# A change to a kernel

A Trainium2 kernel in Tile for eight cores. Each change is traced through the code before it is run; then its result is given, and at the end why.

## The inputs

From the reference program:

~~~python
kernel_name = 'mk_decoder_postln_d1_seqx_r2_e2dfc6'
~~~

The reference program's inputs, by name, type and shape, before any split over the cores:

~~~text
x: bfloat16 [2, 2048, 512]
ctx_1024: bfloat16 [2, 77, 512]
mask_Bx1x1xS2_ff0: bfloat16 [2, 1, 1, 77]
L0_attn_Wqkv: bfloat16 [1536, 512]
L0_attn_Wout: bfloat16 [512, 512]
L0_attn_bout: bfloat16 [512]
L0_xattn_Wq: bfloat16 [512, 512]
L0_xattn_bq: bfloat16 [512]
L0_xattn_Wk: bfloat16 [512, 512]
L0_xattn_bk: bfloat16 [512]
L0_xattn_Wv: bfloat16 [512, 512]
L0_xattn_bv: bfloat16 [512]
L0_xattn_Wo: bfloat16 [512, 512]
L0_xattn_bo: bfloat16 [512]
L0_ffn_w1: bfloat16 [8, 512, 256]
L0_ffn_b1: bfloat16 [8, 256]
L0_ffn_w2: bfloat16 [8, 256, 512]
L0_ffn_b2: bfloat16 [8, 512]
L0_ffn_centroids: bfloat16 [8, 512]
L0_ffn_w_route: bfloat16 [8, 512]
~~~

## The kernel

This version passes the check below.

~~~python
import concourse.bass as bass
from concourse import mybir
FP = mybir.dt.float32
BF = mybir.dt.bfloat16
AF = mybir.ActivationFunctionType
ALU = mybir.AluOpType
AX = mybir.AxisListType
GROUPS = [list(range(8))]
SCALE = 32.0 ** -0.5
EPS = 1e-5
NR = 4
def input_shard_spec():
    return {
        "x": ("hbm", None, None),
        "ctx_1024": ("hbm", None, None),
        "mask_Bx1x1xS2_ff0": ("hbm", None, None, None),
    }
def kernel(tc, ins, outs):
    nc = tc.nc
    out = outs[0]
    x = ins["x"]
    hg = nc.sync.partition_id() // 2
    bat_pe = nc.tensor.partition_id() % 2
    with (
        tc.tile_pool(name="w", bufs=1) as wp,
        tc.tile_pool(name="ld", bufs=2) as ld,
        tc.tile_pool(name="pt", bufs=5) as ptp,
        tc.tile_pool(name="wk", bufs=2) as wk,
        tc.tile_pool(name="dr", bufs=1, space=bass.MemoryType.DRAM) as dr,
        tc.tile_pool(name="sps", bufs=2, space=bass.MemoryType.PSUM) as sps,
        tc.tile_pool(name="ops", bufs=1, space=bass.MemoryType.PSUM) as ops,
        tc.tile_pool(name="qps", bufs=1, space=bass.MemoryType.PSUM) as qps,
        tc.tile_pool(name="mps", bufs=2, space=bass.MemoryType.PSUM) as mps,
    ):
        def misc(shape, dt=FP):
            return mps.tile(shape, dt, name="m", tag="m")
        def qbank(shape, dt=FP):
            return qps.tile(shape, dt, name="q", tag="q")
        xin = [ld.tile([128, 4, 512], BF, name="xin") for r in range(NR)]
        xr = x.rearrange("o (r i p) d -> p (o r) i d", p=128, i=4)
        nc.scalar.dma_start(out=xin[0][:], in_=xr[:, 0, :, :])
        wqkv = wp.tile([128, 3, 512], BF, name="wqkv")
        wr_ = ins["L0_attn_Wqkv"].rearrange("(s c) d -> c s d", s=3)
        nc.sync.dma_start(out=wqkv[:], in_=wr_[bass.ds(hg * 128, 128), :, :])
        nc.sync.dma_start(out=xin[1][:], in_=xr[:, 1, :, :])
        wout = wp.tile([128, 4, 512], BF, name="wout")
        nc.sync.dma_start(out=wout[:], in_=ins["L0_attn_Wout"].rearrange("(k p) n -> p k n", p=128))
        ctx = wp.tile([128, 512], BF, name="ctx")
        nc.sync.dma_start(out=ctx[:77], in_=ins["ctx_1024"].rearrange("b k d -> (b k) d"))
        mrow = wp.tile([1, 77], BF, name="mrow")
        nc.sync.dma_start(out=mrow[:], in_=ins["mask_Bx1x1xS2_ff0"].rearrange("b o u k -> (b o u) k"))
        brow = wp.tile([24, 128], BF, name="brow")
        nc.sync.dma_start(out=brow[0:4], in_=ins["L0_xattn_bq"].rearrange("(g p) -> g p", p=128))
        nc.sync.dma_start(out=brow[4:8], in_=ins["L0_xattn_bk"].rearrange("(g p) -> g p", p=128))
        nc.sync.dma_start(out=brow[8:24], in_=ins["L0_ffn_b1"].rearrange("e (f p) -> (e f) p", p=128))
        for r in range(2, NR):
            nc.sync.dma_start(out=xin[r][:], in_=xr[:, r, :, :])
        wmat = {}
        for n in ("Wk", "Wv", "Wq", "Wo"):
            wmat[n] = wp.tile([128, 4, 512], BF, name="x" + n)
            nc.sync.dma_start(out=wmat[n][:], in_=ins["L0_xattn_" + n].rearrange("(k p) n -> p k n", p=128))
        bcr = wp.tile([128, 3, 512], BF, name="bcr")
        for i, n in enumerate(("L0_attn_bout", "L0_xattn_bv", "L0_xattn_bo")):
            nc.sync.dma_start(out=bcr[:, i, :], in_=ins[n].rearrange("(o d) -> o d", o=1).to_broadcast([128, 512]))
        xres = wp.tile([128, NR, 512], BF, name="xres")
        xsrc = x.rearrange("b (r j t) d -> t (b r) j d", r=NR, j=4)
        nc.sync.dma_start(out=xres[:], in_=xsrc[:, :, bass.ds(hg, 1), :])
        b2 = wp.tile([8, 512], BF, name="b2")
        nc.sync.dma_start(out=b2[:], in_=ins["L0_ffn_b2"][:, :])
        cr = wp.tile([8, 2, 512], BF, name="cr")
        nc.sync.dma_start(out=cr[:, 0, :], in_=ins["L0_ffn_centroids"][:, :])
        nc.sync.dma_start(out=cr[:, 1, :], in_=ins["L0_ffn_w_route"][:, :])
        w1 = wp.tile([128, 8, 4, 256], BF, name="w1")
        w2 = wp.tile([128, 8, 2, 512], BF, name="w2")
        for e in range(0, 8, 2):
            nc.sync.dma_start(out=w1[:, e:e + 2], in_=ins["L0_ffn_w1"][e:e + 2].rearrange("e (k p) h -> p e k h", p=128))
        for e in range(0, 8, 4):
            nc.sync.dma_start(out=w2[:, e:e + 4], in_=ins["L0_ffn_w2"][e:e + 4].rearrange("e (k p) d -> p e k d", p=128))
        ident = wp.tile([128, 128], BF, name="ident")
        tri = wp.tile([128, 128], BF, name="tri")
        mhalf = wp.tile([128, 1], FP, name="mhalf")
        nc.vector.memset(ident[:], 1.0)
        nc.vector.memset(tri[:], 1.0)
        nc.gpsimd.affine_select(ident[:], ident[:], pattern=[[1, 128]], compare_op=ALU.is_equal, fill=0.0, base=0, channel_multiplier=-1)
        nc.gpsimd.affine_select(tri[:], tri[:], pattern=[[1, 128]], compare_op=ALU.is_ge, fill=0.0, base=0, channel_multiplier=-1)
        qblk = [wp.tile([128, 4, 4, 128], BF, name=f"qblk{i}") for i in range(2)]
        nc.vector.memset(qblk[0][:], 0.0)
        nc.gpsimd.memset(mhalf[:], -0.5)
        nc.gpsimd.memset(qblk[1][:], 0.0)
        def transpose_to(dst, srcs, bank, eng=None):
            p, m = srcs[0].shape[0], srcs[0].shape[-1]
            ps = bank([128, len(srcs), 128], BF)
            for i, s in enumerate(srcs):
                nc.tensor.transpose(ps[:m, i, :p], s, ident[:p, :p])
            (eng or nc.vector.tensor_copy)(dst, ps[:m, :, :p])
        wT = wp.tile([128, 3, 4, 128], BF, name="wT")
        kT, vN = [], []
        def qkv(r):
            bank = misc if r == 0 else qbank
            xT = ld.tile([128, 4, 512], BF, name="xT")
            for i in range(4):
                transpose_to(xT[:, :, 128 * i:128 * i + 128], [xin[r][:, i, 128 * k:128 * k + 128] for k in range(4)],
                             (misc, qbank)[i % 2] if r == 0 else qbank, nc.scalar.copy if r == 0 and i % 2 else None)
            if r == 0:
                for s in range(3):
                    transpose_to(wT[:, s], [wqkv[:, s, 128 * k:128 * k + 128] for k in range(4)],
                                 (misc, qbank)[s % 2], nc.scalar.copy if s % 2 else None)
            ps = bank([128, 512])
            for k in range(4):
                nc.tensor.matmul(ps[:], wT[:, 1, k, :], xT[:, k, :], start=k == 0, stop=k == 3)
            t = wp.tile([128, 512], BF, name=f"k_{r}")
            nc.vector.tensor_copy(t[:], ps[:])
            kT.append(t)
            ps = (misc if r == 0 else qbank)([128, 512])
            for k in range(4):
                nc.tensor.matmul(ps[:], wT[:, 0, k, :], xT[:, k, :], start=k == 0, stop=k == 3)
            if r == 0:
                src = ps
            else:
                src = ld.tile([128, 512], BF, name="qtmp", bufs=1)
                nc.vector.tensor_copy(src[:], ps[:])
            for h in range(4):
                cp = nc.scalar.copy if r == 0 and h % 2 else nc.vector.tensor_copy
                cp(qblk[r % 2][32 * h:32 * h + 32, :, h, :], src[32 * h:32 * h + 32].rearrange("p (t q) -> p t q", t=4))
            ps = qbank([128, 4, 128])
            for i in range(4):
                for k in range(4):
                    nc.tensor.matmul(ps[:, i, :], xT[:, k, 128 * i:128 * i + 128], wT[:, 2, k, :], start=k == 0, stop=k == 3)
            t = wp.tile([128, 4, 4, 33], BF, name=f"v_{r}")
            nc.gpsimd.memset(t[:, :, :, 32:33], 1.0)
            nc.vector.tensor_copy(t[:, :, :, 0:32], ps[:].rearrange("p i (h d) -> p i h d", h=4))
            vN.append(t)
        aT = [wp.tile([128, 4, 2, 128], BF, name=f"aT{r}") for r in range(NR)]
        recv = [wp.tile([128, 8, 128], BF, name=f"recv{r}") for r in range(NR)]
        fin = [wp.tile([128, 512], BF, name=f"fin{r}") for r in range(NR)]
        every = [dr.tile([8, 128, 512], BF, name=f"every{r}") for r in range(NR)]
        def attn_round(r):
            units = []
            for qb in (2 * r, 2 * r + 1):
                blk = [(2 * qb + 1, 1), (2 * qb, 1), (2 * qb, 0)] + [(kt, t) for kt in range(2 * qb) for t in range(2)]
                units += [(qb, kt, t, n == 0, n == len(blk) - 1) for n, (kt, t) in enumerate(blk)]
            O = None
            for n in range(0, len(units), 2):
                S = sps.tile([128, 2, 4, 128], FP, name="S", tag="S")
                Pt = ptp.tile([128, 2, 4, 128], BF, name="P")
                for u, (qb, kt, t, first, last) in enumerate(units[n:n + 2]):
                    nc.tensor.matmul(S[:, u].rearrange("p h q -> p (h q)"), kT[kt // 4][:, 128 * (kt % 4):128 * (kt % 4) + 128],
                                     qblk[r % 2][:, 2 * (qb % 2) + t].rearrange("p h q -> p (h q)"), start=True, stop=True)
                nc.scalar.activation(Pt[:], S[:], AF.Exp, scale=SCALE)
                for u, (qb, kt, t, first, last) in enumerate(units[n:n + 2]):
                    if kt == 2 * qb + t:
                        nc.gpsimd.tensor_tensor(Pt[:, u], Pt[:, u], tri[:, None, :].to_broadcast([128, 4, 128]), ALU.mult)
                for u, (qb, kt, t, first, last) in enumerate(units[n:n + 2]):
                    if first:
                        O = ops.tile([128, 2, 4, 33], FP, name="O")
                    for h in range(4):
                        nc.tensor.matmul(O[:, t, h, :], Pt[:, u, h, :], vN[kt // 4][:, kt % 4, h, :],
                                         start=first and h == 0, stop=last, skip_group_check=True)
                    if last:
                        rc = wk.tile([128, 2, 4], FP, name="rc")
                        nc.vector.reciprocal(rc[:], O[:, :, :, 32])
                        an = wk.tile([128, 2, 4, 32], BF, name="an")
                        nc.vector.tensor_tensor(an[:], O[:, :, :, 0:32], rc[:, :, :, None].to_broadcast([128, 2, 4, 32]), ALU.mult)
                        ps = qbank([128, 2, 128], BF)
                        for w in range(2):
                            nc.tensor.transpose(ps[:, w, :], an[:, w].rearrange("p h d -> p (h d)"), ident[:])
                        j0 = 2 * (qb % 2)
                        nc.vector.tensor_copy(aT[r][:, j0:j0 + 2], ps[:, :, None, :].to_broadcast([128, 2, 2, 128]))
        kxb = wp.tile([128, 4, 4, 77], BF, name="kxb")
        vx = wp.tile([128, 16, 33], BF, name="vx")
        mb = wp.tile([128, 1], FP, name="mb")
        bcol = wp.tile([128, 24], FP, name="bcol")
        woutT = wp.tile([128, 4, 512], BF, name="woutT")
        wrT = wp.tile([128, 4, 16], BF, name="wrT")
        identf = wp.tile([1, 1], FP, name="identf")
        def prep():
            nc.gpsimd.memset(kxb[:], 0.0)
            nc.gpsimd.memset(identf[:], 1.0)
            for k in range(4):
                transpose_to(woutT[:, k, :].rearrange("p (a b) -> p a b", a=4), [wout[:, o, 128 * k:128 * k + 128] for o in range(4)], misc)
            ps = misc([128, 24], BF)
            nc.tensor.transpose(ps[:], brow[:], ident[:24, :24])
            nc.vector.tensor_copy(bcol[:], ps[:])
            ctxT = wk.tile([128, 4, 77], BF, name="ctxT", bufs=1)
            transpose_to(ctxT[:], [ctx[:77, 128 * k:128 * k + 128] for k in range(4)], misc)
            ps = misc([128, 4, 77])
            for g in range(4):
                for k in range(4):
                    nc.tensor.matmul(ps[:, g, :], wmat["Wk"][:, k, 128 * g:128 * g + 128], ctxT[:, k], start=k == 0, stop=k == 3)
            for q in range(4):
                rows = slice(32 * q, 32 * q + 32)
                nc.vector.tensor_tensor(kxb[rows, :, q, :], ps[rows], bcol[rows, 4:8, None].to_broadcast([32, 4, 77]), ALU.add)
            ps = misc([128, 512])
            for k in range(4):
                nc.tensor.matmul(ps[:77], ctxT[:, k, :], wmat["Wv"][:, k, :], start=k == 0, stop=k == 3)
            nc.gpsimd.memset(vx[:, :, 32:33], 1.0)
            nc.vector.tensor_tensor(vx[:77, :, 0:32], ps[:77].rearrange("p (h d) -> p h d", h=16),
                                    bcr[:77, 1].rearrange("p (h d) -> p h d", h=16), ALU.add)
            ms = wk.tile([1, 77], FP, name="ms")
            mm = wk.tile([1, 1], FP, name="mm")
            nc.vector.tensor_scalar(ms[:], mrow[:], -1e9, None, ALU.mult)
            nc.vector.tensor_reduce(mm[:], ms[:], AX.X, ALU.max)
            ms2 = wk.tile([1, 77], FP, name="ms2")
            nc.vector.tensor_scalar(ms2[:], ms[:], mm[:], None, ALU.subtract)
            ps = misc([128, 1])
            nc.tensor.transpose(ps[:77, :], ms2[:], identf[:1, :1])
            nc.vector.tensor_copy(mb[:77], ps[:77])
            crn = wk.tile([8, 2, 512], BF, name="crn", bufs=1)
            sq = wk.tile([8, 512], FP, name="sq", bufs=1)
            ss = wk.tile([8, 1], FP, name="ss")
            nc.vector.tensor_tensor(sq[:], cr[:, 0, :], cr[:, 0, :], ALU.mult)
            nc.vector.tensor_reduce(ss[:], sq[:], AX.X, ALU.add)
            nc.vector.tensor_scalar(ss[:], ss[:], 1e-24, None, ALU.max)
            ci = wk.tile([8, 1], FP, name="ci")
            nc.gpsimd.tensor_tensor(ci[:], ss[:], mhalf[:8], ALU.pow)
            nc.vector.tensor_scalar(crn[:, 0, :], cr[:, 0, :], ci[:], None, ALU.mult)
            nc.vector.tensor_copy(crn[:, 1, :], cr[:, 1, :])
            ps = misc([128, 4, 2, 8], BF)
            for k in range(4):
                for u in range(2):
                    nc.tensor.transpose(ps[:, k, u, :], crn[:, u, 128 * k:128 * k + 128], ident[:8, :8])
            nc.vector.tensor_copy(wrT[:], ps[:].rearrange("p k u e -> p k (u e)"))
        def layernorm(y, st, *dsts):
            bs = wk.tile([128, 6], FP, name="bs")
            nc.vector.bn_stats(bs[:], y)
            nc.vector.bn_aggr(st[:, 0:2], bs[:])
            ve = wk.tile([128, 1], FP, name="ve")
            nc.vector.tensor_scalar(ve[:], st[:, 1:2], EPS, None, ALU.add)
            nc.gpsimd.tensor_tensor(st[:, 2:3], ve[:], mhalf[:], ALU.pow)
            for dst in dsts:
                nc.vector.tensor_scalar(dst, y, st[:, 0:1], st[:, 2:3], ALU.subtract, ALU.mult)
        def post_a(r):
            R = recv[r][:].rearrange("p (g b) t -> p g b t", b=2)
            xrb = wk.tile([128, 512], FP, name="xrb")
            nc.gpsimd.tensor_tensor(xrb[:], xres[:, r], bcr[:, 0], ALU.add)
            ps = misc([128, 512])
            for g in range(4):
                nc.tensor.matmul(ps[:], R[:, g, bass.ds(bat_pe, 1), :].rearrange("p o t -> p (o t)"), woutT[:, g, :], start=g == 0, stop=g == 3)
            y = wk.tile([128, 512], FP, name="y")
            nc.vector.tensor_tensor(y[:], ps[:], xrb[:], ALU.add)
            x1 = wk.tile([128, 512], BF, name="x1")
            x1b = y
            st = wk.tile([128, 4], FP, name="st")
            layernorm(y[:], st, x1[:], x1b[:])
            x1T = wk.tile([128, 4, 128], BF, name="x1T")
            transpose_to(x1T[:], [x1[:, 128 * k:128 * k + 128] for k in range(4)], misc)
            nc.gpsimd.tensor_tensor(x1b[:], x1b[:], bcr[:, 2], ALU.add)
            ps = misc([128, 4, 128])
            for g in range(4):
                for k in range(4):
                    nc.tensor.matmul(ps[:, g, :], wmat["Wq"][:, k, 128 * g:128 * g + 128], x1T[:, k, :], start=k == 0, stop=k == 3)
            qx = wk.tile([128, 4, 128], BF, name="qx")
            nc.vector.tensor_tensor(qx[:], ps[:], bcol[:, 0:4, None].to_broadcast([128, 4, 128]), ALU.add)
            ax = wk.tile([128, 4, 4, 32], BF, name="ax")
            Px = wk.tile([128, 4, 4, 128], BF, name="Px")
            for g in range(4):
                S = misc([128, 4, 128])
                for q in range(4):
                    nc.tensor.matmul(S[:77, q, :], kxb[:, g, q, :], qx[:, g, :], start=True, stop=True)
                nc.scalar.activation(Px[:77, g], S[:77], AF.Exp, bias=mb[:77, 0:1], scale=SCALE)
            for gp in range(2):
                O = misc([128, 2, 4, 33])
                for gg in range(2):
                    for q in range(4):
                        g = 2 * gp + gg
                        nc.tensor.matmul(O[:, gg, q, :], Px[:77, g, q, :], vx[:77, 4 * g + q, :], start=True, stop=True)
                rx = wk.tile([128, 2, 4], FP, name="rx")
                nc.vector.reciprocal(rx[:], O[:, :, :, 32])
                nc.vector.tensor_tensor(ax[:, 2 * gp:2 * gp + 2], O[:, :, :, 0:32], rx[:, :, :, None].to_broadcast([128, 2, 4, 32]), ALU.mult)
            axT = wk.tile([128, 4, 128], BF, name="axT")
            transpose_to(axT[:], [ax[:, g].rearrange("p q d -> p (q d)") for g in range(4)], misc)
            ps = misc([128, 512])
            for g in range(4):
                nc.tensor.matmul(ps[:], axT[:, g, :], wmat["Wo"][:, g, :], start=g == 0, stop=g == 3)
            y = wk.tile([128, 512], FP, name="y2", bufs=NR)
            nc.vector.tensor_tensor(y[:], ps[:], x1b[:], ALU.add)
            x2 = wk.tile([128, 512], BF, name="x2")
            x2f = y
            st = wk.tile([128, 4], FP, name="st")
            layernorm(y[:], st, x2[:], x2f[:])
            x2T = wk.tile([128, 4, 128], BF, name="x2T", bufs=NR)
            transpose_to(x2T[:], [x2[:, 128 * k:128 * k + 128] for k in range(4)], misc)
            x2l = wk.tile([128, 512], BF, name="x2l", bufs=1)
            nc.gpsimd.tensor_tensor(x2l[:], x2f[:], x2[:], ALU.subtract)
            x2lT = wk.tile([128, 4, 128], BF, name="x2lT", bufs=1)
            transpose_to(x2lT[:], [x2l[:, 128 * k:128 * k + 128] for k in range(4)], misc)
            ps = misc([128, 16])
            for n, t in enumerate((x2T, x2lT)):
                for k in range(4):
                    nc.tensor.matmul(ps[:], t[:, k, :], wrT[:, k, :], start=n + k == 0, stop=n + k == 4)
            rt = wk.tile([128, 16], FP, name="rt")
            nc.vector.tensor_copy(rt[:], ps[:])
            n2 = wk.tile([128, 2], FP, name="n2")
            nc.vector.tensor_scalar(n2[:, 0:1], st[:, 1:2], st[:, 2:3], st[:, 2:3], ALU.mult, ALU.mult)
            nc.vector.tensor_scalar(n2[:, 0:1], n2[:, 0:1], 512.0, 1e-24, ALU.mult, ALU.max)
            nc.gpsimd.tensor_tensor(n2[:, 1:2], n2[:, 0:1], mhalf[:], ALU.pow)
            lg = wk.tile([128, 8], FP, name="lg")
            nc.vector.scalar_tensor_tensor(lg[:], rt[:, 0:8], n2[:, 1:2], rt[:, 8:16], ALU.mult, ALU.add)
            mx = wk.tile([128, 8], FP, name="mx")
            nc.vector.max(mx[:], lg[:])
            nm = wk.tile([128, 1], FP, name="nm")
            nc.vector.tensor_scalar(nm[:], mx[:, 0:1], -1.0, None, ALU.mult)
            ex = wk.tile([128, 8], FP, name="ex")
            nc.scalar.activation(ex[:], lg[:], AF.Exp, bias=nm[:])
            gt = wk.tile([128, 8], FP, name="gt")
            gs = wk.tile([128, 2], FP, name="gs")
            nc.vector.scalar_tensor_tensor(gt[:], lg[:], mx[:, 1:2], ex[:], ALU.is_ge, ALU.mult, accum_out=gs[:, 0:1])
            nc.vector.reciprocal(gs[:, 1:2], gs[:, 0:1])
            gb = wk.tile([128, 8], BF, name="gb")
            nc.vector.tensor_scalar(gb[:], gt[:], gs[:, 1:2], None, ALU.mult)
            ps = misc([8, 128], BF)
            nc.tensor.transpose(ps[:], gb[:], ident[:])
            gT = wk.tile([8, 128], BF, name="gT", bufs=NR)
            nc.vector.tensor_copy(gT[:], ps[:])
            G = wk.tile([128, 8, 128], BF, name="G", bufs=NR)
            for i in range(2):
                ps = misc([128, 4, 128])
                for e in range(4):
                    nc.tensor.matmul(ps[:, e, :], gb[:, 4 * i + e:4 * i + e + 1].to_broadcast([128, 128]), ident[:], start=True, stop=True)
                nc.vector.tensor_copy(G[:, 4 * i:4 * i + 4, :], ps[:])
            return x2f, x2T, gT, G
        def moe(r, x2f, x2T, gT, G):
            hs = []
            for i in range(2):
                ps = sps.tile([128, 8, 128], FP, name="S", tag="S")
                h = wk.tile([128, 8, 128], BF, name=f"h{i}")
                for t in range(8):
                    e, hf = 4 * i + t // 2, t % 2
                    for k in range(4):
                        nc.tensor.matmul(ps[:, t, :], w1[:, e, k, 128 * hf:128 * hf + 128], x2T[:, k, :], start=k == 0, stop=k == 3)
                for t in range(8):
                    nc.scalar.activation(h[:, t], ps[:, t], AF.Gelu, bias=bcol[:, 8 + 8 * i + t:9 + 8 * i + t])
                    if t % 4 == 3:
                        sl = h[:, t - 3:t + 1, :].rearrange("p (e f) t -> p e f t", f=2)
                        e = 4 * i + t // 4 * 2
                        nc.vector.tensor_tensor(sl, sl, G[:, e:e + 2, None, :].to_broadcast([128, 2, 2, 128]), ALU.mult)
                hs.append(h)
            ps = misc([128, 512])
            nc.tensor.matmul(ps[:], gT[:], b2[:], start=True, stop=False)
            for i in range(2):
                for t in range(8):
                    e, hf = 4 * i + t // 2, t % 2
                    nc.tensor.matmul(ps[:], hs[i][:, t, :], w2[:, e, hf, :], start=False, stop=(i == 1 and t == 7))
            y = wk.tile([128, 512], FP, name="y")
            nc.vector.tensor_tensor(y[:], ps[:], x2f[:], ALU.add)
            st = wk.tile([128, 4], FP, name="st")
            layernorm(y[:], st, fin[r][:])
        with tc.collective(replica_groups=GROUPS, shared_outs=[t[:] for t in recv + every], sems=2 * NR) as cc:
            def exchange(r):
                inc = cc.remote_dma_broadcast_einops(recv[r][:], aT[r][:].rearrange("p j b t -> p (j b) t"),
                                                     remote_sem=cc.sems[r], rearrange="R p S t -> S p R t")
                cc.wait_inc(cc.sems[r], inc, acquire=[recv[r][:]])
            def gather(r):
                inc = cc.remote_dma_broadcast_einops(every[r][:], fin[r][:], remote_sem=cc.sems[NR + r], repeat="R p f -> S R p f")
                cc.wait_inc(cc.sems[NR + r], inc, acquire=[every[r][:]])
                for b in range(2):
                    dst = out[b, 512 * r:512 * r + 512, :].rearrange("(c t) d -> c t d", c=4)
                    src = every[r][:].rearrange("(j b) t d -> j b t d", b=2)
                    nc.sync.dma_start(out=dst, in_=src[:, b])
            for r in range(NR):
                qkv(r)
                attn_round(r)
                exchange(r)
            prep()
            mids = [post_a(r) for r in range(NR)]
            for r in range(NR):
                moe(r, *mids[r])
                gather(r)
~~~

## The check

Each version is built for the chip and then run in the instruction-level simulator with its race detector on. The run must end, and the outputs must be finite and agree with the reference within bounds. A version can fail by a data race, a semaphore race, a deadlock, NaN or inf, wrong values, a read of memory that it has not written, or a refusal by the build. The simulator fills memory that was never written with NaN and refuses most reads of bytes that still belong to an earlier tile. Tile gives a tile its slot at its first write; tiles of one tag take their slots in the order in which the code first writes them, while other ready work may be reordered; a deadlock over slots is found when the kernel is built.

## Change 1, to the kernel above

~~~diff
--- before.py
+++ after.py
@@ -1,3 +1,4 @@
+import math
 import concourse.bass as bass
 from concourse import mybir
 FP = mybir.dt.float32
@@ -15,6 +16,36 @@
         "ctx_1024": ("hbm", None, None),
         "mask_Bx1x1xS2_ff0": ("hbm", None, None, None),
     }
+class Plan:
+    def __init__(self):
+        self.t = 0.0
+        self.act_t = 0.0
+        self.table = "exp"
+        self.s_free = [0.0, 0.0]
+        self.m_free = [0.0, 0.0]
+    def act(self, ready, dur, table=None):
+        if table and table != self.table:
+            self.act_t += 1283
+            self.table = table
+        self.act_t = max(self.act_t, ready) + dur
+        return self.act_t
+    def run(self, gens):
+        live = [[prio, g, next(g)] for prio, g in gens]
+        while live:
+            best = None
+            for item in live:
+                ready = item[2][0]() if callable(item[2][0]) else item[2][0]
+                if ready is None:
+                    continue
+                key = (max(ready, self.t), item[0])
+                if best is None or key < best[0]:
+                    best = (key, item)
+            (at, _), item = best
+            self.t = at + item[2][1]
+            try:
+                item[2] = item[1].send(self.t)
+            except StopIteration:
+                live.remove(item)
 def kernel(tc, ins, outs):
     nc = tc.nc
     out = outs[0]
@@ -86,6 +117,8 @@
         qblk = [wp.tile([128, 4, 4, 128], BF, name=f"qblk{i}") for i in range(2)]
         nc.vector.memset(qblk[0][:], 0.0)
         nc.gpsimd.memset(mhalf[:], -0.5)
+        euler = wp.tile([128, 1], FP, name="euler")
+        nc.gpsimd.memset(euler[:], math.e)
         nc.gpsimd.memset(qblk[1][:], 0.0)
         def transpose_to(dst, srcs, bank, eng=None):
             p, m = srcs[0].shape[0], srcs[0].shape[-1]
@@ -95,41 +128,60 @@
             (eng or nc.vector.tensor_copy)(dst, ps[:m, :, :p])
         wT = wp.tile([128, 3, 4, 128], BF, name="wT")
         kT, vN = [], []
+        plan = Plan()
+        known = {}
+        def m_slot():
+            return plan.m_free[0]
+        def m_done(t):
+            plan.m_free.pop(0)
+            plan.m_free.append(t)
         def qkv(r):
-            bank = misc if r == 0 else qbank
+            first = r == 0
             xT = ld.tile([128, 4, 512], BF, name="xT")
+            t = 0.0
             for i in range(4):
+                t = yield (t if not first else 0, 264)
                 transpose_to(xT[:, :, 128 * i:128 * i + 128], [xin[r][:, i, 128 * k:128 * k + 128] for k in range(4)],
-                             (misc, qbank)[i % 2] if r == 0 else qbank, nc.scalar.copy if r == 0 and i % 2 else None)
-            if r == 0:
+                             (misc, qbank)[i % 2] if first else qbank, nc.scalar.copy if first and i % 2 else None)
+                t += 700
+            if first:
                 for s in range(3):
+                    yield (0, 264)
                     transpose_to(wT[:, s], [wqkv[:, s, 128 * k:128 * k + 128] for k in range(4)],
                                  (misc, qbank)[s % 2], nc.scalar.copy if s % 2 else None)
-            ps = bank([128, 512])
+            t = yield (t, 1052)
+            ps = (misc if first else qbank)([128, 512])
             for k in range(4):
                 nc.tensor.matmul(ps[:], wT[:, 1, k, :], xT[:, k, :], start=k == 0, stop=k == 3)
-            t = wp.tile([128, 512], BF, name=f"k_{r}")
-            nc.vector.tensor_copy(t[:], ps[:])
-            kT.append(t)
-            ps = (misc if r == 0 else qbank)([128, 512])
+            kt = wp.tile([128, 512], BF, name=f"k_{r}")
+            nc.vector.tensor_copy(kt[:], ps[:])
+            kT.append(kt)
+            t = yield (t if first else t + 900, 1052)
+            ps = (misc if first else qbank)([128, 512])
             for k in range(4):
                 nc.tensor.matmul(ps[:], wT[:, 0, k, :], xT[:, k, :], start=k == 0, stop=k == 3)
-            if r == 0:
+            if first:
                 src = ps
             else:
                 src = ld.tile([128, 512], BF, name="qtmp", bufs=1)
                 nc.vector.tensor_copy(src[:], ps[:])
             for h in range(4):
-                cp = nc.scalar.copy if r == 0 and h % 2 else nc.vector.tensor_copy
+                cp = nc.scalar.copy if first and h % 2 else nc.vector.tensor_copy
                 cp(qblk[r % 2][32 * h:32 * h + 32, :, h, :], src[32 * h:32 * h + 32].rearrange("p (t q) -> p t q", t=4))
+            known["qk", r] = t + 2000
+            t = yield (t if first else t + 900, 1056)
             ps = qbank([128, 4, 128])
             for i in range(4):
                 for k in range(4):
                     nc.tensor.matmul(ps[:, i, :], xT[:, k, 128 * i:128 * i + 128], wT[:, 2, k, :], start=k == 0, stop=k == 3)
-            t = wp.tile([128, 4, 4, 33], BF, name=f"v_{r}")
-            nc.gpsimd.memset(t[:, :, :, 32:33], 1.0)
-            nc.vector.tensor_copy(t[:, :, :, 0:32], ps[:].rearrange("p i (h d) -> p i h d", h=4))
-            vN.append(t)
+            v = wp.tile([128, 4, 4, 33], BF, name=f"v_{r}")
+            nc.gpsimd.memset(v[:, :, :, 32:33], 1.0)
+            known["last"] = nc.vector.tensor_copy(v[:, :, :, 0:32], ps[:].rearrange("p i (h d) -> p i h d", h=4))
+            vN.append(v)
+            known["v", r] = t + 1200
+        def qkv_all(rounds):
+            for r in rounds:
+                yield from qkv(r)
         aT = [wp.tile([128, 4, 2, 128], BF, name=f"aT{r}") for r in range(NR)]
         recv = [wp.tile([128, 8, 128], BF, name=f"recv{r}") for r in range(NR)]
         fin = [wp.tile([128, 512], BF, name=f"fin{r}") for r in range(NR)]
@@ -139,20 +191,29 @@
             for qb in (2 * r, 2 * r + 1):
                 blk = [(2 * qb + 1, 1), (2 * qb, 1), (2 * qb, 0)] + [(kt, t) for kt in range(2 * qb) for t in range(2)]
                 units += [(qb, kt, t, n == 0, n == len(blk) - 1) for n, (kt, t) in enumerate(blk)]
-            O = None
-            for n in range(0, len(units), 2):
+            state = {"o_free": 0.0}
+            def scores(n, end):
                 S = sps.tile([128, 2, 4, 128], FP, name="S", tag="S")
                 Pt = ptp.tile([128, 2, 4, 128], BF, name="P")
                 for u, (qb, kt, t, first, last) in enumerate(units[n:n + 2]):
                     nc.tensor.matmul(S[:, u].rearrange("p h q -> p (h q)"), kT[kt // 4][:, 128 * (kt % 4):128 * (kt % 4) + 128],
                                      qblk[r % 2][:, 2 * (qb % 2) + t].rearrange("p h q -> p (h q)"), start=True, stop=True)
                 nc.scalar.activation(Pt[:], S[:], AF.Exp, scale=SCALE)
+                done = plan.act(end + 150, 910, "exp")
+                plan.s_free.pop(0)
+                plan.s_free.append(done + 60)
+                ready = done + 100
                 for u, (qb, kt, t, first, last) in enumerate(units[n:n + 2]):
                     if kt == 2 * qb + t:
-                        nc.gpsimd.tensor_tensor(Pt[:, u], Pt[:, u], tri[:, None, :].to_broadcast([128, 4, 128]), ALU.mult)
+                        nc.vector.tensor_tensor(Pt[:, u], Pt[:, u], tri[:, None, :].to_broadcast([128, 4, 128]), ALU.mult)
+                        ready += 500
+                return Pt, ready
+            def values(n, Pt, ready):
                 for u, (qb, kt, t, first, last) in enumerate(units[n:n + 2]):
                     if first:
-                        O = ops.tile([128, 2, 4, 33], FP, name="O")
+                        state["O"] = ops.tile([128, 2, 4, 33], FP, name="O", tag="O")
+                    O = state["O"]
+                    end = yield (max(ready, known["v", r], state["o_free"] if first else 0), 100)
                     for h in range(4):
                         nc.tensor.matmul(O[:, t, h, :], Pt[:, u, h, :], vN[kt // 4][:, kt % 4, h, :],
                                          start=first and h == 0, stop=last, skip_group_check=True)
@@ -161,11 +222,37 @@
                         nc.vector.reciprocal(rc[:], O[:, :, :, 32])
                         an = wk.tile([128, 2, 4, 32], BF, name="an")
                         nc.vector.tensor_tensor(an[:], O[:, :, :, 0:32], rc[:, :, :, None].to_broadcast([128, 2, 4, 32]), ALU.mult)
-                        ps = qbank([128, 2, 128], BF)
-                        for w in range(2):
-                            nc.tensor.transpose(ps[:, w, :], an[:, w].rearrange("p h d -> p (h d)"), ident[:])
-                        j0 = 2 * (qb % 2)
-                        nc.vector.tensor_copy(aT[r][:, j0:j0 + 2], ps[:, :, None, :].to_broadcast([128, 2, 2, 128]))
+                        state["o_free"] = end + 900
+                        state["out"] = (qb, an, end + 1000)
+            def output(qb, an, ready):
+                end = yield (lambda: max(ready, m_slot()), 132)
+                ps = misc([128, 2, 128], BF)
+                for w in range(2):
+                    nc.tensor.transpose(ps[:, w, :], an[:, w].rearrange("p h d -> p (h d)"), ident[:])
+                j0 = 2 * (qb % 2)
+                nc.vector.tensor_copy(aT[r][:, j0:j0 + 2], ps[:, :, None, :].to_broadcast([128, 2, 2, 128]))
+                m_done(end + 700)
+                known["aT", r] = end + 700
+            pend = []
+            wait = 0
+            for n in range(0, len(units), 2):
+                end = yield (lambda: max(known["qk", r], plan.s_free[0]) if ("qk", r) in known else None, 526)
+                pend.append((n, *scores(n, end)))
+                if len(pend) > 2:
+                    yield from values(*pend.pop(0))
+                if "out" in state:
+                    wait += 1
+                    if wait > 1:
+                        yield from output(*state.pop("out"))
+                        wait = 0
+            for p in pend:
+                yield from values(*p)
+            yield from output(*state.pop("out"))
+        def attn_all():
+            for r in range(NR):
+                yield from attn_round(r)
+                exchange(r)
+                known["recv", r] = known["aT", r] + 3000
         kxb = wp.tile([128, 4, 4, 77], BF, name="kxb")
         vx = wp.tile([128, 16, 33], BF, name="vx")
         mb = wp.tile([128, 1], FP, name="mb")
@@ -176,13 +263,31 @@
         def prep():
             nc.gpsimd.memset(kxb[:], 0.0)
             nc.gpsimd.memset(identf[:], 1.0)
+            nc.gpsimd.memset(vx[:, :, 32:33], 1.0)
+            def late():
+                return known.get(("v", 0))
             for k in range(4):
+                t = yield (lambda: late() and max(late(), m_slot()), 264)
                 transpose_to(woutT[:, k, :].rearrange("p (a b) -> p a b", a=4), [wout[:, o, 128 * k:128 * k + 128] for o in range(4)], misc)
+                m_done(t + 700)
+            t = yield (lambda: max(12000, m_slot()), 300)
+            with tc.issue_after(known["last"].ins):
+                ms = wk.tile([1, 77], FP, name="ms")
+                mm = wk.tile([1, 1], FP, name="mm")
+                nc.vector.tensor_scalar(ms[:], mrow[:], -1e9, None, ALU.mult)
+                nc.vector.tensor_reduce(mm[:], ms[:], AX.X, ALU.max)
+                ms2 = wk.tile([1, 77], FP, name="ms2")
+                nc.vector.tensor_scalar(ms2[:], ms[:], mm[:], None, ALU.subtract)
             ps = misc([128, 24], BF)
             nc.tensor.transpose(ps[:], brow[:], ident[:24, :24])
             nc.vector.tensor_copy(bcol[:], ps[:])
+            m_done(t + 600)
+            t = yield (lambda: max(15000, m_slot()), 160)
             ctxT = wk.tile([128, 4, 77], BF, name="ctxT", bufs=1)
             transpose_to(ctxT[:], [ctx[:77, 128 * k:128 * k + 128] for k in range(4)], misc)
+            m_done(t + 700)
+            tc_ = t + 800
+            t = yield (lambda: max(tc_, m_slot()), 640)
             ps = misc([128, 4, 77])
             for g in range(4):
                 for k in range(4):
@@ -190,36 +295,39 @@
             for q in range(4):
                 rows = slice(32 * q, 32 * q + 32)
                 nc.vector.tensor_tensor(kxb[rows, :, q, :], ps[rows], bcol[rows, 4:8, None].to_broadcast([32, 4, 77]), ALU.add)
+            m_done(t + 2200)
+            t = yield (lambda: max(tc_, m_slot()), 1052)
             ps = misc([128, 512])
             for k in range(4):
                 nc.tensor.matmul(ps[:77], ctxT[:, k, :], wmat["Wv"][:, k, :], start=k == 0, stop=k == 3)
-            nc.gpsimd.memset(vx[:, :, 32:33], 1.0)
             nc.vector.tensor_tensor(vx[:77, :, 0:32], ps[:77].rearrange("p (h d) -> p h d", h=16),
                                     bcr[:77, 1].rearrange("p (h d) -> p h d", h=16), ALU.add)
-            ms = wk.tile([1, 77], FP, name="ms")
-            mm = wk.tile([1, 1], FP, name="mm")
-            nc.vector.tensor_scalar(ms[:], mrow[:], -1e9, None, ALU.mult)
-            nc.vector.tensor_reduce(mm[:], ms[:], AX.X, ALU.max)
-            ms2 = wk.tile([1, 77], FP, name="ms2")
-            nc.vector.tensor_scalar(ms2[:], ms[:], mm[:], None, ALU.subtract)
+            m_done(t + 1200)
+            t = yield (m_slot, 200)
             ps = misc([128, 1])
             nc.tensor.transpose(ps[:77, :], ms2[:], identf[:1, :1])
             nc.vector.tensor_copy(mb[:77], ps[:77])
+            m_done(t + 500)
             crn = wk.tile([8, 2, 512], BF, name="crn", bufs=1)
             sq = wk.tile([8, 512], FP, name="sq", bufs=1)
             ss = wk.tile([8, 1], FP, name="ss")
-            nc.vector.tensor_tensor(sq[:], cr[:, 0, :], cr[:, 0, :], ALU.mult)
-            nc.vector.tensor_reduce(ss[:], sq[:], AX.X, ALU.add)
-            nc.vector.tensor_scalar(ss[:], ss[:], 1e-24, None, ALU.max)
             ci = wk.tile([8, 1], FP, name="ci")
-            nc.gpsimd.tensor_tensor(ci[:], ss[:], mhalf[:8], ALU.pow)
-            nc.vector.tensor_scalar(crn[:, 0, :], cr[:, 0, :], ci[:], None, ALU.mult)
-            nc.vector.tensor_copy(crn[:, 1, :], cr[:, 1, :])
+            with tc.issue_after(known["last"].ins):
+                nc.vector.tensor_tensor(sq[:], cr[:, 0, :], cr[:, 0, :], ALU.mult)
+                nc.vector.tensor_reduce(ss[:], sq[:], AX.X, ALU.add)
+                nc.vector.tensor_scalar(ss[:], ss[:], 1e-24, None, ALU.max)
+                nc.gpsimd.tensor_tensor(ci[:], ss[:], mhalf[:8], ALU.pow)
+                nc.vector.tensor_scalar(crn[:, 0, :], cr[:, 0, :], ci[:], None, ALU.mult)
+                nc.vector.tensor_copy(crn[:, 1, :], cr[:, 1, :])
+            tc2 = t + 4000
+            t = yield (lambda: max(tc2, m_slot()), 300)
             ps = misc([128, 4, 2, 8], BF)
             for k in range(4):
                 for u in range(2):
                     nc.tensor.transpose(ps[:, k, u, :], crn[:, u, 128 * k:128 * k + 128], ident[:8, :8])
             nc.vector.tensor_copy(wrT[:], ps[:].rearrange("p k u e -> p k (u e)"))
+            m_done(t + 500)
+            known["prep"] = t
         def layernorm(y, st, *dsts):
             bs = wk.tile([128, 6], FP, name="bs")
             nc.vector.bn_stats(bs[:], y)
@@ -230,9 +338,12 @@
             for dst in dsts:
                 nc.vector.tensor_scalar(dst, y, st[:, 0:1], st[:, 2:3], ALU.subtract, ALU.mult)
         def post_a(r):
+            def at(t):
+                return lambda: max(t, m_slot())
             R = recv[r][:].rearrange("p (g b) t -> p g b t", b=2)
             xrb = wk.tile([128, 512], FP, name="xrb")
             nc.gpsimd.tensor_tensor(xrb[:], xres[:, r], bcr[:, 0], ALU.add)
+            t = yield (lambda: max(known["recv", r], m_slot()) if ("recv", r) in known and "prep" in known else None, 1052)
             ps = misc([128, 512])
             for g in range(4):
                 nc.tensor.matmul(ps[:], R[:, g, bass.ds(bat_pe, 1), :].rearrange("p o t -> p (o t)"), woutT[:, g, :], start=g == 0, stop=g == 3)
@@ -242,23 +353,34 @@
             x1b = y
             st = wk.tile([128, 4], FP, name="st")
             layernorm(y[:], st, x1[:], x1b[:])
+            m_done(t + 900)
+            t = yield (at(t + 3300), 264)
             x1T = wk.tile([128, 4, 128], BF, name="x1T")
             transpose_to(x1T[:], [x1[:, 128 * k:128 * k + 128] for k in range(4)], misc)
             nc.gpsimd.tensor_tensor(x1b[:], x1b[:], bcr[:, 2], ALU.add)
+            m_done(t + 600)
+            t = yield (at(t + 680), 1056)
             ps = misc([128, 4, 128])
             for g in range(4):
                 for k in range(4):
                     nc.tensor.matmul(ps[:, g, :], wmat["Wq"][:, k, 128 * g:128 * g + 128], x1T[:, k, :], start=k == 0, stop=k == 3)
             qx = wk.tile([128, 4, 128], BF, name="qx")
             nc.vector.tensor_tensor(qx[:], ps[:], bcol[:, 0:4, None].to_broadcast([128, 4, 128]), ALU.add)
+            m_done(t + 900)
+            tq = t + 950
+            px = []
             ax = wk.tile([128, 4, 4, 32], BF, name="ax")
             Px = wk.tile([128, 4, 4, 128], BF, name="Px")
             for g in range(4):
+                t = yield (at(tq), 264)
                 S = misc([128, 4, 128])
                 for q in range(4):
                     nc.tensor.matmul(S[:77, q, :], kxb[:, g, q, :], qx[:, g, :], start=True, stop=True)
                 nc.scalar.activation(Px[:77, g], S[:77], AF.Exp, bias=mb[:77, 0:1], scale=SCALE)
+                px.append(plan.act(t + 200, 580, "exp"))
+                m_done(px[-1] + 60)
             for gp in range(2):
+                t = yield (at(px[2 * gp + 1] + 100), 200)
                 O = misc([128, 2, 4, 33])
                 for gg in range(2):
                     for q in range(4):
@@ -267,8 +389,12 @@
                 rx = wk.tile([128, 2, 4], FP, name="rx")
                 nc.vector.reciprocal(rx[:], O[:, :, :, 32])
                 nc.vector.tensor_tensor(ax[:, 2 * gp:2 * gp + 2], O[:, :, :, 0:32], rx[:, :, :, None].to_broadcast([128, 2, 4, 32]), ALU.mult)
+                m_done(t + 900)
+            t = yield (at(t + 1000), 264)
             axT = wk.tile([128, 4, 128], BF, name="axT")
             transpose_to(axT[:], [ax[:, g].rearrange("p q d -> p (q d)") for g in range(4)], misc)
+            m_done(t + 600)
+            t = yield (at(t + 700), 1052)
             ps = misc([128, 512])
             for g in range(4):
                 nc.tensor.matmul(ps[:], axT[:, g, :], wmat["Wo"][:, g, :], start=g == 0, stop=g == 3)
@@ -278,18 +404,27 @@
             x2f = y
             st = wk.tile([128, 4], FP, name="st")
             layernorm(y[:], st, x2[:], x2f[:])
+            m_done(t + 900)
+            t = yield (at(t + 3400), 264)
             x2T = wk.tile([128, 4, 128], BF, name="x2T", bufs=NR)
             transpose_to(x2T[:], [x2[:, 128 * k:128 * k + 128] for k in range(4)], misc)
+            m_done(t + 600)
+            known["x2T", r] = t + 700
+            known["x2Tt", r] = x2T
             x2l = wk.tile([128, 512], BF, name="x2l", bufs=1)
             nc.gpsimd.tensor_tensor(x2l[:], x2f[:], x2[:], ALU.subtract)
+            t = yield (at(t + 1600), 264)
             x2lT = wk.tile([128, 4, 128], BF, name="x2lT", bufs=1)
             transpose_to(x2lT[:], [x2l[:, 128 * k:128 * k + 128] for k in range(4)], misc)
+            m_done(t + 600)
+            t = yield (at(t + 700), 220)
             ps = misc([128, 16])
-            for n, t in enumerate((x2T, x2lT)):
+            for n, src in enumerate((x2T, x2lT)):
                 for k in range(4):
-                    nc.tensor.matmul(ps[:], t[:, k, :], wrT[:, k, :], start=n + k == 0, stop=n + k == 4)
+                    nc.tensor.matmul(ps[:], src[:, k, :], wrT[:, k, :], start=n + k == 0, stop=n + k == 4)
             rt = wk.tile([128, 16], FP, name="rt")
             nc.vector.tensor_copy(rt[:], ps[:])
+            m_done(t + 300)
             n2 = wk.tile([128, 2], FP, name="n2")
             nc.vector.tensor_scalar(n2[:, 0:1], st[:, 1:2], st[:, 2:3], st[:, 2:3], ALU.mult, ALU.mult)
             nc.vector.tensor_scalar(n2[:, 0:1], n2[:, 0:1], 512.0, 1e-24, ALU.mult, ALU.max)
@@ -298,53 +433,89 @@
             nc.vector.scalar_tensor_tensor(lg[:], rt[:, 0:8], n2[:, 1:2], rt[:, 8:16], ALU.mult, ALU.add)
             mx = wk.tile([128, 8], FP, name="mx")
             nc.vector.max(mx[:], lg[:])
-            nm = wk.tile([128, 1], FP, name="nm")
-            nc.vector.tensor_scalar(nm[:], mx[:, 0:1], -1.0, None, ALU.mult)
+            df = wk.tile([128, 8], FP, name="df")
+            nc.vector.tensor_scalar(df[:], lg[:], mx[:, 0:1], None, ALU.subtract)
             ex = wk.tile([128, 8], FP, name="ex")
-            nc.scalar.activation(ex[:], lg[:], AF.Exp, bias=nm[:])
+            if r == NR - 1:
+                nc.gpsimd.tensor_tensor(ex[:], euler[:].to_broadcast([128, 8]), df[:], ALU.pow)
+                t += 1700
+            else:
+                t = yield (t + 1100, 0)
+                nc.scalar.activation(ex[:], df[:], AF.Exp)
+                plan.act(t, 200, "exp")
             gt = wk.tile([128, 8], FP, name="gt")
             gs = wk.tile([128, 2], FP, name="gs")
             nc.vector.scalar_tensor_tensor(gt[:], lg[:], mx[:, 1:2], ex[:], ALU.is_ge, ALU.mult, accum_out=gs[:, 0:1])
             nc.vector.reciprocal(gs[:, 1:2], gs[:, 0:1])
             gb = wk.tile([128, 8], BF, name="gb")
             nc.vector.tensor_scalar(gb[:], gt[:], gs[:, 1:2], None, ALU.mult)
+            t = yield (at(t + 1700), 100)
             ps = misc([8, 128], BF)
             nc.tensor.transpose(ps[:], gb[:], ident[:])
             gT = wk.tile([8, 128], BF, name="gT", bufs=NR)
             nc.vector.tensor_copy(gT[:], ps[:])
+            m_done(t + 400)
+            tg = t
             G = wk.tile([128, 8, 128], BF, name="G", bufs=NR)
             for i in range(2):
+                t = yield (at(tg), 264)
                 ps = misc([128, 4, 128])
                 for e in range(4):
                     nc.tensor.matmul(ps[:, e, :], gb[:, 4 * i + e:4 * i + e + 1].to_broadcast([128, 128]), ident[:], start=True, stop=True)
                 nc.vector.tensor_copy(G[:, 4 * i:4 * i + 4, :], ps[:])
-            return x2f, x2T, gT, G
-        def moe(r, x2f, x2T, gT, G):
-            hs = []
+                m_done(t + 900)
+            known["G", r] = t + 900
+            mids[r] = (x2f, x2T, gT, G)
+        def moe(r):
+            yield (lambda: known.get(("G", r)) if r < NR - 1 else known.get(("x2T", r)), 0)
+            hs, hd = [], []
+            x2T = known["x2Tt", r]
             for i in range(2):
+                t = yield (lambda: plan.s_free[0], 32 * 66)
                 ps = sps.tile([128, 8, 128], FP, name="S", tag="S")
                 h = wk.tile([128, 8, 128], BF, name=f"h{i}")
-                for t in range(8):
-                    e, hf = 4 * i + t // 2, t % 2
+                for u in range(8):
+                    e, hf = 4 * i + u // 2, u % 2
                     for k in range(4):
-                        nc.tensor.matmul(ps[:, t, :], w1[:, e, k, 128 * hf:128 * hf + 128], x2T[:, k, :], start=k == 0, stop=k == 3)
-                for t in range(8):
-                    nc.scalar.activation(h[:, t], ps[:, t], AF.Gelu, bias=bcol[:, 8 + 8 * i + t:9 + 8 * i + t])
-                    if t % 4 == 3:
-                        sl = h[:, t - 3:t + 1, :].rearrange("p (e f) t -> p e f t", f=2)
-                        e = 4 * i + t // 4 * 2
-                        nc.vector.tensor_tensor(sl, sl, G[:, e:e + 2, None, :].to_broadcast([128, 2, 2, 128]), ALU.mult)
+                        nc.tensor.matmul(ps[:, u, :], w1[:, e, k, 128 * hf:128 * hf + 128], x2T[:, k, :], start=k == 0, stop=k == 3)
+                for u in range(8):
+                    nc.scalar.activation(h[:, u], ps[:, u], AF.Gelu, bias=bcol[:, 8 + 8 * i + u:9 + 8 * i + u])
+                plan.act(t - 1600, 0, "gelu")
+                done = plan.act(t - 1600, 2010, "gelu")
+                plan.s_free.pop(0)
+                plan.s_free.append(done + 60)
                 hs.append(h)
-            ps = misc([128, 512])
+                hd.append(done + 500)
+            yield (lambda: known.get(("G", r)), 0)
+            x2f, _, gT, G = mids[r]
+            for i in range(2):
+                for u in range(0, 8, 4):
+                    sl = hs[i][:, u:u + 4, :].rearrange("p (e f) t -> p e f t", f=2)
+                    e = 4 * i + u // 2
+                    nc.vector.tensor_tensor(sl, sl, G[:, e:e + 2, None, :].to_broadcast([128, 2, 2, 128]), ALU.mult)
+            t = yield (max(hd[0], known["G", r] + 300, known.get("q_free", 0)), 263)
+            ps = qbank([128, 512])
             nc.tensor.matmul(ps[:], gT[:], b2[:], start=True, stop=False)
             for i in range(2):
-                for t in range(8):
-                    e, hf = 4 * i + t // 2, t % 2
-                    nc.tensor.matmul(ps[:], hs[i][:, t, :], w2[:, e, hf, :], start=False, stop=(i == 1 and t == 7))
+                for u in range(0, 8, 2):
+                    t = yield (hd[i], 526)
+                    for v in (u, u + 1):
+                        e, hf = 4 * i + v // 2, v % 2
+                        nc.tensor.matmul(ps[:], hs[i][:, v, :], w2[:, e, hf, :], start=False, stop=(i == 1 and v == 7))
+            known["q_free"] = t + 800
             y = wk.tile([128, 512], FP, name="y")
             nc.vector.tensor_tensor(y[:], ps[:], x2f[:], ALU.add)
             st = wk.tile([128, 4], FP, name="st")
             layernorm(y[:], st, fin[r][:])
+            gather(r)
+        def moe_all():
+            yield (lambda: known.get(("aT", NR - 1)), 0)
+            for r in range(NR):
+                yield from moe(r)
+        def post_all():
+            for r in range(NR):
+                yield from post_a(r)
+        mids = {}
         with tc.collective(replica_groups=GROUPS, shared_outs=[t[:] for t in recv + every], sems=2 * NR) as cc:
             def exchange(r):
                 inc = cc.remote_dma_broadcast_einops(recv[r][:], aT[r][:].rearrange("p j b t -> p (j b) t"),
@@ -357,12 +528,5 @@
                     dst = out[b, 512 * r:512 * r + 512, :].rearrange("(c t) d -> c t d", c=4)
                     src = every[r][:].rearrange("(j b) t d -> j b t d", b=2)
                     nc.sync.dma_start(out=dst, in_=src[:, b])
-            for r in range(NR):
-                qkv(r)
-                attn_round(r)
-                exchange(r)
-            prep()
-            mids = [post_a(r) for r in range(NR)]
-            for r in range(NR):
-                moe(r, *mids[r])
-                gather(r)
+            with tc.manual_schedule(engines={mybir.EngineType.PE, mybir.EngineType.Activation}):
+                plan.run([(0, attn_all()), (1, post_all()), (3, qkv_all(range(NR))), (2, prep()), (4, moe_all())])
~~~

### Trace

1. The hunks in order.
 - `Plan`: a Python-only clock that picks which generator emits next.
 - `euler`: a [128,1] fp32 tile in `wp`.
 - `qkv`: split by yields; same `m`/`q` banks, `qblk[r % 2]`, `kT`, `vN`.
 - `attn_round`: `S`, `P`, `O` tiles, two pairs of lag, mask moved to Vector, output transposes moved from `q` to `m`.
 - `prep`: `vx` and `ms` work moved up, `issue_after` added.
 - `post_a`: yields, `df` for `nm`, a `pow` in place of Exp at r=3.
 - `moe`: gates multiplied later, final sum in `q` instead of `m`, `gather` inside.
 - Tail: `manual_schedule` on PE and Activation, one `plan.run`.

2. `Plan.run`. Each generator is primed by `next(g)`, later resumed by `send(self.t)`. A None readiness is skipped. If all were None, unpacking `best` would raise. At the start qkv has readiness 0; while qkv lives, its readiness is always a number. After it ends, `qk` and `v` exist for all rounds, so attn is always ready; after attn, `recv` 3 opens post. `prep` is not gated by attn. No empty round exists.

3. First trips by hand. qkv(0): four transposes end at 1056, wT at 1848, K at 2900, Q at 3952 (`known["qk",0]` = 5952), V at 5008 (`known["v",0]` = 6208). Scores of round 0 start at 5952. `values` evaluates `known["v", r]` eagerly, so a missing key would break the build. It first runs after three scores, at about 8322, long after 5008. For r=1: K runs about 12698 to 13750, Q 14650 to 15702 (`qk` = 17702), V 16602 to 17658. V is emitted before the first score. Rounds 2 and 3 have their V emitted while an earlier, longer round is running. The keys exist.

4. Does qkv(r) overwrite `qblk[r % 2]` before round r-2 has read it? The line `cp(qblk[r % 2][32 * h:...` has no gate on attention, and dependencies follow emission order, so an early emission would give wrong scores without a race. Round 0 has 10 units, five pairs, and its last score ends at about 11202; Q of round 2 falls at about 24000. For r=3 against round 1: 26 units make 13 pairs, starting at 17702 and paced by 910 on ACT, so the last score is near 29000 plus delays.

5. The qkv(3) side of that question. qkv(2) starts at 17658; four transposes each cost 264 plus 700, K ends near 22600, Q near 24500, V near 26500. qkv(3) transposes end near 29400, K near 31100, so Q starts no earlier than about 32000. That is an unobstructed chain at lowest priority (3), while attn has priority 0 and is taken whenever ready; prep and post delay qkv more than attn. The margin is about 3 µs of planned time: thin, but with the scores ahead. This is an estimate for the middle trip, not a full run of the clock.

6. `out` handling. Round 0: `values(2)` finishes unit 2 and sets `out`; `wait` is 1. At n=8 `wait` is 2 and the output is emitted. The drain finishes unit 9 and pops again. Round 1: unit 10 lies in pair n=10, emitted at n=14, output at n=16; the second comes at the end. Both halves of `aT[r]` are written before `exchange(r)`.

7. Slots with PE and ACT in fixed order: deadlock needs a tag with more live tiles than slots.
 - `m` (2): every misc tile is allocated, filled and read between two yields.
 - `S` (2): scores and its Exp are in one step; moe's eight Gelus are in the step of their matmuls.
 - `P` (5): at most three pending pairs.
 - `O` (1): a new one starts after the old one's reciprocal and multiply were emitted.
 - `q` (1): moe holds it over yields, but `moe_all` waits for `aT` 3, after the last qkv.

 None exceeds its count.

8. Work tags shared by post and moe. `y` (2): post's `y`, alias `x1b`, lives over steps until `y2`; moe's lives in one step. Two at most. `st` (2): post's second one lives until `n2`, moe's in one step, again two. `y2`, `x2T`, `gT`, `G` have four. `x2l` and `x2lT` are used serially by one post generator. `h0`/`h1` last one moe, and moes are serial.

9. Priming emits `xrb` on GpSimd early, and it reads `xres` and `bcr`, whose loads follow `xin[2]` and `xin[3]` in the code. Could the queue lock behind it? `xin` has two slots, so those loads await reads in qkv(0) and qkv(1); a strictly code-ordered GpSimd would hold back `v_0`'s ones, which `values` needs before qkv(1)'s last transposes. But only PE and Activation are in `manual_schedule`; Sync and GpSimd work that is ready may move ahead. With loads of other tags free to go, the dependency graph has no cycle: xin[2] needs qkv(0), xin[3] needs qkv(1), and neither needs xrb.

10. Moved reads. `ms2` is written before its transpose at `ps[:77, :]`. `vx` column 32 is set at priming, columns 0:32 before post, which requires `"prep" in known`. `known["last"]` exists because prep's first step waits for `("v", 0)`. For moe(3), `x2Tt` is stored along with `x2T`; `mids[r]` is read only after `known["G", r]`, set in the same step as `mids[r]`. `bcol` is earlier in prep.

11. New operands. The mask on Vector has two SBUF inputs starting at partition 0, as the Trainium skill's VectorE page advises (same quadrant). `euler[:].to_broadcast([128, 8])` with `df` and `pow` on GpSimd touches SBUF only; e^(lg−max) equals the former Exp, df ≤ 0, so no overflow. `df` is a legal pointer-scalar subtract.

12. PSUM. `S` 2×4096 B is four banks, `O` one, `q` one, `m` two: eight, unchanged. The moe sum in `q` has `start=True` on the gT matmul and `start=False` afterwards; the Trainium skill's PSUM page says a `first_mm` clears the bits of the whole bank, and no other group enters that bank while the sum is open, since qkv has ended and output moved to `m`.

13. Collectives: `cc.sems[r]` and `cc.sems[NR + r]` are each used once, each `recv` and `every` is its own buffer, and the emission order is the same on all cores. The wait's implementing engine is not shown.

14. Weighing: no certain fault was found. The riskiest access is qkv(3)'s write of `qblk[1]` against round 1's scores, closed by the planned order in which `t = yield (t if first else t + 900, 1052)` at priority 3 trails attention at priority 0. The forecast is that it passes; wrong values from that overwrite, or a slot deadlock, are the residual risks.

Verdict before the run: it passes the check (chance of passing: 80 in 100).

### Result

The version passed the check.

## Why change 1 passed

A near version read memory that it had not written, or went out of bounds:

~~~text
concourse.bass_interp.WorkerFailure: Worker process crashed during simulation: 1 (exit code 1), 2 (exit code 1), 3 (exit code 1), 4 (exit code 1), 5 (exit code 1), 6 (exit code 1), 7 (exit code 1), 8 (exit code 1)
Worker 1 raised RuntimeError: Attempt to read data for sbuf tensor mb_204 (id: 46) accessed memory that's uninitialized
(The other workers' errors are in this exception's `raised`, and on stderr.)
~~~

From that version to this one:

~~~diff
--- before.py
+++ after.py
@@ -328,4 +328,5 @@
             nc.vector.tensor_copy(wrT[:], ps[:].rearrange("p k u e -> p k (u e)"))
             m_done(t + 500)
+            known["prep"] = t
         def layernorm(y, st, *dsts):
             bs = wk.tile([128, 6], FP, name="bs")
@@ -343,5 +344,5 @@
             xrb = wk.tile([128, 512], FP, name="xrb")
             nc.gpsimd.tensor_tensor(xrb[:], xres[:, r], bcr[:, 0], ALU.add)
-            t = yield (lambda: max(known["recv", r], m_slot()) if ("recv", r) in known else None, 1052)
+            t = yield (lambda: max(known["recv", r], m_slot()) if ("recv", r) in known and "prep" in known else None, 1052)
             ps = misc([128, 512])
             for g in range(4):
@@ -529,3 +530,3 @@
                     nc.sync.dma_start(out=dst, in_=src[:, b])
             with tc.manual_schedule(engines={mybir.EngineType.PE, mybir.EngineType.Activation}):
-                plan.run([(0, attn_all()), (1, post_all()), (2, qkv_all(range(NR))), (3, prep()), (4, moe_all())])
+                plan.run([(0, attn_all()), (1, post_all()), (3, qkv_all(range(NR))), (2, prep()), (4, moe_all())])
~~~

In the first kernel `prep()` ran to its end before any `post_a(r)` was traced. Change 1 lets a planned clock choose the order, so a consumer can be emitted before its producer. Tile takes dependencies from the accesses traced so far; a read emitted before its writer gets no edge to it.

The place at risk is `bias=mb[:77, 0:1]` in `post_a`, since `nc.vector.tensor_copy(mb[:77], ps[:77])` stands late in `prep`. Two lines close it: `known["prep"] = t`, set after the `mb` and `wrT` copies, and the condition `"prep" in known` on `post_a`'s first yield. Every post step after that yield, with its reads of `kxb`, `vx`, `mb` and `wrT`, is therefore emitted after all of `prep`, whatever the clock says.

The near version lacked both and opened post on `("recv", r) in known` alone, with `prep()` at priority 3 behind qkv at 2. Its run stopped on `mb_204` "accessed memory that's uninitialized"; the biased Exp is the only line that reads `mb`. Putting prep ahead of qkv only brings it earlier; the gate makes the order certain. The rule comes from the code and the message.

On a chip. No chip run of this version is shown, and a pass in the simulator leaves that open.

The trace in hindsight. The forecast was right. Step 10 decided it with `"prep" in known`, but used it only for `vx`; `mb` and `wrT` were not named, and step 14 put the main risk at `qblk`.

Step 2, "`recv` 3 opens post": post opens on `recv` 0 and also needs `"prep" in known`.

Step 5, "qkv(2) starts at 17658": prep at priority 2 takes 17658 to 18298, round 1's first score follows at 18298, and the recount puts qkv(2)'s first transpose at 22780. So "K ends near 22600" and step 4's "about 24000" are false: K ends no earlier than 27688, Q starts no earlier than 28588. The `qblk` margin grows. Step 5 also calls 3 the lowest priority, but `moe_all` has 4.

Step 3, "Rounds 2 and 3 have their V emitted while an earlier, longer round is running", fails for round 2: the recount emits round 1's last output at 35092 and V of round 2 at 36188, still ahead of round 2's first score.

Step 9 rests on the check's rule that other ready work may be reordered and on a reading of `manual_schedule` that the printed code does not show; the pass settles its deadlock doubt and the `qblk` doubt for this build.

To carry over. When straight-line tracing becomes generators picked by a planned clock, check for each tile that one generator writes and another reads that a yield ahead of the reader's first read is gated on a flag set after the last write; priorities and estimated times alone do not order them.
